# A change to a kernel

A Trainium2 kernel in Tile. Each change is traced through the code before it is run; then its result is given, and at the end why.

## The kernel

This version passes the check below.

~~~python
from contextlib import ExitStack
import concourse.bass as bass
import concourse.tile as tile
from concourse import mybir
from concourse._compat import with_exitstack
from concourse.masks import make_identity
F32 = mybir.dt.float32
I32 = mybir.dt.int32
AF = mybir.ActivationFunctionType
ALU = mybir.AluOpType
AX = mybir.AxisListType
PSUM = bass.MemoryType.PSUM
DRAM = bass.MemoryType.DRAM
P = 128
WIN = 4
KIN = 112
MOUT = 104
JC = 64
JZ = 16
JP = 8
JQ = 4
JS = 32
HB = 8
GN_EPS = 1e-5
LN_EPS = 1e-6
_NAMES = [
    "src_mask", "norm_scale", "norm_bias", "Wl", "bl", "Wr", "br", "Wlg", "blg", "Wrg", "brg",
    "Wog", "bog", "out_norm_scale", "out_norm_bias", "Wo", "bo",
]
def col(v: bass.AP) -> bass.AP:
    return v.rearrange("(p o) -> p o", o=1)
def row(v: bass.AP) -> bass.AP:
    return v.rearrange("(o n) -> o n", o=1)
def mid(v: bass.AP, n: int) -> bass.AP:
    p, c = v.shape
    return v.unsqueeze(1).broadcast_to([p, n, c])
def last(v: bass.AP, n: int) -> bass.AP:
    p, c = v.shape
    return v.unsqueeze(2).broadcast_to([p, c, n])
class Block:
    def __init__(self, o: int, n: int):
        self.o = o
        self.m = min(MOUT, n - o)
        self.s = max(0, min(o - WIN, n - KIN))
        self.off = o - self.s
@with_exitstack
def tile_two_banded_layers(
    ctx: ExitStack,
    tc: tile.TileContext,
    x: bass.AP,
    layers: list,
    out: bass.AP,
):
    nc = tc.nc
    _, L, _, D = x.shape
    H = layers[0]["Wl"].shape[1]
    x, out = x[0], out[0]
    G = D // 2
    blocks = [Block(o, L) for o in range(0, L, MOUT)]
    n_chunks = L // JC
    const = ctx.enter_context(tc.tile_pool(name="const", bufs=1))
    dram = ctx.enter_context(tc.tile_pool(name="dram", bufs=1, space=DRAM))
    ps = ctx.enter_context(tc.tile_pool(name="ps", bufs=4, space=PSUM))
    ps2 = ctx.enter_context(tc.tile_pool(name="ps2", bufs=2, space=PSUM))
    mid_x = dram.tile([L, L, D], F32, name="mid_x")
    ident = const.tile([P, P], F32, name="ident")
    make_identity(nc, ident)
    avg = const.tile([P, P], F32, name="avg")
    nc.vector.memset(avg, 1.0 / P)
    ones_row = const.tile([1, P], F32, name="ones_row")
    nc.vector.memset(ones_row, 1.0)
    half = const.tile([P, JC], F32, name="half")
    nc.vector.memset(half, -0.5)
    def one_bank():
        return ps.tile([P, 512], F32, tag="ps", name="bank")
    def two_banks():
        return ps2.tile([P, JQ, 2 * H], F32, tag="ps2", name="banks")
    def power(o: bass.AP, v: bass.AP):
        p, n = v.shape
        nc.gpsimd.tensor_tensor(o, v, half[:p, :n], ALU.pow)
    def load_layer(i: int, w: dict, tmp) -> dict:
        r = {}
        raw = tmp.tile([D, 5 * H], F32, tag="raw", name=f"raw{i}")
        brow = tmp.tile([1, 5 * H], F32, tag="brow", name=f"brow{i}")
        for n, nm in enumerate(("r", "rg", "l", "lg", "og")):
            nc.sync.dma_start(raw[:, n * H : (n + 1) * H], w[f"W{nm}"])
            nc.sync.dma_start(brow[:, n * H : (n + 1) * H], row(w[f"b{nm}"]))
        ns = tmp.tile([D, 1], F32, tag="ns", name=f"ns{i}")
        nb = tmp.tile([D, 1], F32, tag="nb", name=f"nb{i}")
        nc.sync.dma_start(ns, col(w["norm_scale"]))
        nc.sync.dma_start(nb, col(w["norm_bias"]))
        aug = const.tile([D + 1, 5 * H], F32, tag=f"aug{i}", name=f"aug{i}")
        nc.vector.tensor_scalar(aug[:D, :], raw, ns, None, ALU.mult)
        for lo, hi in ((0, 4 * H), (4 * H, 5 * H)):
            pb = one_bank()
            nc.tensor.matmul(pb[:1, : hi - lo], lhsT=nb, rhs=raw[:, lo:hi], start=True, stop=True)
            nc.vector.tensor_tensor(brow[:, lo:hi], pb[:1, : hi - lo], brow[:, lo:hi], ALU.add)
        nc.sync.dma_start(aug[D : D + 1, :], brow)
        r["right"], r["left"], r["gate"] = aug[:, : 2 * H], aug[:, 2 * H : 4 * H], aug[:, 4 * H :]
        r["Wo"] = const.tile([H, D], F32, tag=f"Wo{i}", name=f"Wo{i}")
        nc.sync.dma_start(r["Wo"], w["Wo"])
        for k, nm in (("os", "out_norm_scale"), ("ob", "out_norm_bias")):
            r[k] = const.tile([H, 1], F32, tag=f"{k}{i}", name=f"{k}{i}")
            nc.sync.dma_start(r[k], col(w[nm]))
        bo = tmp.tile([1, D], F32, tag="bo", name=f"bo{i}")
        nc.sync.dma_start(bo, row(w["bo"]))
        mi = tmp.tile([1, L], I32, tag="mi", name=f"mi{i}")
        nc.sync.dma_start(mi, w["src_mask"])
        mf = tmp.tile([1, L], F32, tag="mf", name=f"mf{i}")
        nc.vector.tensor_copy(mf, mi)
        pb = one_bank()
        nc.tensor.matmul(pb[:, :D], lhsT=ones_row, rhs=bo, start=True, stop=True)
        r["add"] = const.tile([P, D], F32, tag=f"add{i}", name=f"add{i}")
        nc.vector.tensor_copy(r["add"], pb[:, :D])
        pb = one_bank()
        nc.tensor.matmul(pb[:, :L], lhsT=ones_row, rhs=mf, start=True, stop=True)
        r["m"] = const.tile([P, L], F32, tag=f"m{i}", name=f"m{i}")
        nc.vector.tensor_copy(r["m"], pb[:, :L])
        return r
    def spread(o: bass.AP, v: bass.AP):
        nc.vector.tensor_copy(o.rearrange("p (g t) -> p g t", t=2), last(v, 2))
    ga = const.tile([P, D], F32, name="ga")
    gb = const.tile([P, D], F32, name="gb")
    mu0 = const.tile([P, D], F32, name="mu0")
    def group_affine(mean: bass.AP, var: bass.AP, pool):
        rs = pool.tile([P, G], F32, name="g_rs")
        nc.vector.tensor_scalar(rs, var, GN_EPS, None, ALU.add)
        power(rs, rs)
        sh = pool.tile([P, G], F32, name="g_sh")
        nc.vector.scalar_tensor_tensor(sh, mean, -1.0, rs, ALU.mult, ALU.mult)
        spread(ga, rs)
        spread(gb, sh)
    def input_stats():
        flat = x.rearrange("h w c -> (h w) c").rearrange("(p n) c -> p n c", p=P)
        per = L * L // P
        nt = min(128, per)
        n_t = per // nt
        sub = max(1, 2 * nt // 512)
        with tc.tile_pool(name="gnx", bufs=3) as gx, tc.tile_pool(name="gns", bufs=1) as gs:
            st = gs.tile([P, G, n_t, 6], F32, name="gn_st")
            for t in range(n_t):
                xt = gx.tile([P, nt, D], F32, name="gn_x")
                nc.sync.dma_start(xt, flat[:, t * nt : (t + 1) * nt, :])
                for g in range(G):
                    nc.vector.bn_stats(st[:, g, t, :], xt[:, :, 2 * g : 2 * g + 2])
            mv = gs.tile([P, G, 2], F32, name="gn_mv")
            for g in range(G):
                nc.vector.bn_aggr(mv[:, g, :], st[:, g, :, :].rearrange("p t s -> p (t s)"))
            pm = one_bank()
            mean = gs.tile([P, G], F32, name="gn_mean")
            nc.vector.tensor_copy(mean, mv[:, :, 0])
            nc.tensor.matmul(pm[:, :G], lhsT=avg, rhs=mean, start=True, stop=True)
            tot = gs.tile([P, G], F32, name="gn_tot")
            nc.vector.tensor_copy(tot, pm[:, :G])
            dev = gs.tile([P, G], F32, name="gn_dev")
            nc.vector.tensor_tensor(dev, mean, tot, ALU.subtract)
            nc.vector.tensor_tensor(dev, dev, dev, ALU.mult)
            nc.vector.tensor_tensor(dev, dev, mv[:, :, 1], ALU.add)
            pv = one_bank()
            nc.tensor.matmul(pv[:, :G], lhsT=avg, rhs=dev, start=True, stop=True)
            var = gs.tile([P, G], F32, name="gn_var")
            nc.vector.tensor_copy(var, pv[:, :G])
            spread(mu0, tot)
            group_affine(tot, var, gs)
    with tc.tile_pool(name="setup", bufs=1) as tmp:
        par = [load_layer(i, w, tmp) for i, w in enumerate(layers)]
    input_stats()
    nc.vector.tensor_tensor(par[0]["add"], par[0]["add"], mu0, ALU.subtract)
    nc.vector.tensor_tensor(par[1]["add"], par[1]["add"], mu0, ALU.add)
    keep = ctx.enter_context(tc.tile_pool(name="keep", bufs=1))
    A = keep.tile([P, H, MOUT], F32, name="A")
    R = keep.tile([P, H, JC], F32, name="R")
    O = keep.tile([P, JC, H], F32, name="O")
    zT = [keep.tile([D + 1, JP // 2, 2, KIN], F32, name=f"zT{i}") for i in range(2)]
    for t in zT:
        nc.vector.memset(t[D : D + 1, :, :, :], 1.0)
    sum1 = keep.tile([P, JP * D], F32, name="sum1")
    sum2 = keep.tile([P, JP * D], F32, name="sum2")
    nc.gpsimd.memset(sum1, 0.0)
    nc.gpsimd.memset(sum2, 0.0)
    band = keep.tile([P, MOUT], F32, name="band")
    gpool = ctx.enter_context(tc.tile_pool(name="gates", bufs=JC // JQ + 2))
    xp = ctx.enter_context(tc.tile_pool(name="xp", bufs=2))
    xo = ctx.enter_context(tc.tile_pool(name="xo", bufs=2))
    wk = ctx.enter_context(tc.tile_pool(name="wk", bufs=2))
    w1 = ctx.enter_context(tc.tile_pool(name="w1", bufs=1))
    sm = ctx.enter_context(tc.tile_pool(name="sm", bufs=2))
    state = {"zT": 0}
    def normalised(src: bass.AP, blk: Block, j0: int, n: int):
        z = xp.tile([KIN, JZ, D], F32, tag="z", name="z")[:, :n, :]
        nc.sync.dma_start(z, src[blk.s : blk.s + KIN, j0 : j0 + n, :])
        nc.gpsimd.tensor_tensor(z, z, mid(ga[:KIN], n), ALU.mult)
        nc.gpsimd.tensor_tensor(z, z, mid(gb[:KIN], n), ALU.add)
        mean = sm.tile([KIN, JZ], F32, tag="z_m", name="z_m")[:, :n]
        nc.vector.tensor_reduce(mean, z, AX.X, ALU.add)
        nc.vector.tensor_scalar(mean, mean, 1.0 / D, None, ALU.mult)
        nc.gpsimd.tensor_tensor(z, z, last(mean, D), ALU.subtract)
        sq = w1.tile([KIN, JZ, D], F32, tag="sq", name="sq")[:, :n, :]
        nc.scalar.activation(sq, z, AF.Square)
        rs = sm.tile([KIN, JZ], F32, tag="z_r", name="z_r")[:, :n]
        nc.vector.tensor_reduce(rs, sq, AX.X, ALU.add)
        nc.vector.tensor_scalar(rs, rs, 1.0 / D, LN_EPS, ALU.mult, ALU.add)
        power(rs, rs)
        nc.vector.tensor_tensor(z, z, last(rs, D), ALU.mult)
        return z
    def transposed(z: bass.AP, j: int):
        t = zT[state["zT"]]
        state["zT"] ^= 1
        pt = one_bank()
        for k in range(JP // 2):
            nc.tensor.transpose(
                pt[:, k * KIN : (k + 1) * KIN],
                z[:, j + 2 * k : j + 2 * k + 2, :].rearrange("p j c -> p (j c)"),
                ident[:KIN, :KIN],
            )
        pt = pt[:, : JP // 2 * KIN].rearrange("q (k p) -> q k p", p=KIN)
        for e in range(2):
            nc.scalar.copy(t[:D, :, e, :], pt[e * D : (e + 1) * D])
        return t.rearrange("c k e p -> c (k e) p")
    def gated(t: bass.AP, j: int, w: bass.AP):
        pr = two_banks()
        for q in range(JQ):
            nc.tensor.matmul(pr[:KIN, q, :], lhsT=t[:, j + q, :], rhs=w, start=True, stop=True)
        sg = wk.tile([KIN, JQ, H], F32, tag="sg", name="sg")
        nc.scalar.activation(sg, pr[:KIN, :, H:], AF.Sigmoid)
        return pr[:KIN, :, :H], sg
    def build_A(src: bass.AP, w: dict, mask: bass.AP, blk: Block):
        mi = sm.tile([KIN, 1], I32, tag="mcol_i", name="mcol_i")
        nc.sync.dma_start(mi, mask[0, blk.s : blk.s + KIN].rearrange("(p o) -> p o", o=1))
        mc = sm.tile([KIN, 1], F32, tag="mcol", name="mcol")
        nc.vector.tensor_copy(mc, mi)
        b = band[:KIN, : blk.m]
        nc.vector.tensor_scalar(b, w["m"][:KIN, blk.o : blk.o + blk.m], mc, mc, ALU.mult, ALU.mult)
        for sign in (1, -1):
            nc.gpsimd.affine_select(
                out=b, in_=b, pattern=[[-sign, blk.m]], base=WIN - sign * blk.off,
                channel_multiplier=sign, compare_op=ALU.is_ge, fill=0.0,
            )
        steps = [(j, min(JZ, blk.m - j)) for j in range(0, blk.m, JZ)]
        nxt = normalised(src, blk, blk.o, steps[0][1])
        for k, (j0, n) in enumerate(steps):
            z = nxt
            if k + 1 < len(steps):
                nxt = normalised(src, blk, blk.o + steps[k + 1][0], steps[k + 1][1])
            for j in range(0, n, JP):
                t = transposed(z, j)
                for q in range(0, JP, JQ):
                    i = j0 + j + q
                    v, sg = gated(t, q, w["left"])
                    nc.gpsimd.tensor_tensor(sg, sg, last(b[:, i : i + JQ], H), ALU.mult)
                    nc.vector.tensor_tensor(
                        A[:KIN, :, i : i + JQ].rearrange("p h i -> p i h"), v, sg, ALU.mult
                    )
                yield
    def project(src: bass.AP, w: dict, blk: Block, c: int, first, gates: list):
        nxt = first
        for j0 in range(0, JC, JZ):
            z = nxt
            if j0 + JZ < JC:
                nxt = normalised(src, blk, c * JC + j0 + JZ, JZ)
            for j in range(0, JZ, JP):
                t = transposed(z, j)
                for q in range(0, JP, JQ):
                    v, sg = gated(t, q, w["right"])
                    jr = j0 + j + q
                    nc.vector.tensor_tensor(
                        R[:KIN, :, jr : jr + JQ].rearrange("p h j -> p j h"), v, sg, ALU.mult
                    )
                    pg = one_bank()[:, : JQ * blk.m].rearrange("h (j p) -> h j p", p=blk.m)
                    nc.tensor.matmul(
                        pg, lhsT=w["gate"], rhs=t[:, q : q + JQ, blk.off : blk.off + blk.m],
                        start=True, stop=True,
                    )
                    g = gpool.tile([H, JQ * MOUT], F32, tag="gate", name="gate")[:, : JQ * blk.m]
                    nc.scalar.activation(g, pg.rearrange("h j p -> h (j p)"), AF.Sigmoid)
                    gates.append(g)
                yield
    def mix(blk: Block):
        for h0 in range(0, H, HB):
            pb = one_bank()[: blk.m, :].rearrange("i (h j) -> i h j", j=JC)
            for h in range(HB):
                nc.tensor.matmul(
                    pb[:, h, :], lhsT=A[:KIN, h0 + h, : blk.m], rhs=R[:KIN, h0 + h, :],
                    start=True, stop=True,
                )
            o = O[: blk.m, :, h0 : h0 + HB].rearrange("i j h -> i h j")
            if h0 // HB % 2:
                nc.scalar.copy(o, pb)
            else:
                nc.vector.tensor_copy(o, pb)
    def finish(src: bass.AP, dst: bass.AP, w: dict, blk: Block, c: int, gates: list, stats: bool):
        m = blk.m
        rows = slice(blk.o, blk.o + m)
        for j1 in range(0, JC, JS):
            st = sm.tile([MOUT, JS, 6], F32, tag="o_st", name="o_st")[:m]
            for j in range(JS):
                nc.vector.bn_stats(st[:, j, :], O[:m, j1 + j, :])
            jm = slice(c * JC + j1, c * JC + j1 + JS)
            nm = sm.tile([MOUT, JS], F32, tag="o_nm", name="o_nm")[:m]
            df = sm.tile([MOUT, JS], F32, tag="o_df", name="o_df")[:m]
            rs = sm.tile([MOUT, JS], F32, tag="o_rs", name="o_rs")[:m]
            nc.vector.tensor_tensor(nm, st[:, :, 1], st[:, :, 4], ALU.add)
            nc.vector.tensor_scalar(nm, nm, -0.5, None, ALU.mult)
            nc.vector.tensor_tensor(df, st[:, :, 1], st[:, :, 4], ALU.subtract)
            nc.vector.tensor_tensor(df, df, df, ALU.mult)
            nc.vector.tensor_tensor(rs, st[:, :, 2], st[:, :, 5], ALU.add)
            nc.vector.scalar_tensor_tensor(rs, df, H / 4.0, rs, ALU.mult, ALU.add)
            nc.vector.scalar_tensor_tensor(rs, rs, 1.0 / H, w["m"][:m, jm], ALU.mult, ALU.mult)
            nc.vector.tensor_tensor(rs, rs, w["m"][:m, jm], ALU.mult)
            nc.vector.tensor_scalar(rs, rs, LN_EPS, None, ALU.add)
            power(rs, rs)
            nc.vector.tensor_tensor(rs, rs, w["m"][:m, jm], ALU.mult)
            for j2 in range(0, JS, JZ):
                jx = c * JC + j1 + j2
                xr = xo.tile([MOUT, JZ, D], F32, tag="xr", name="xr")[:m]
                nc.sync.dma_start(xr, src[rows, jx : jx + JZ, :])
                nc.gpsimd.tensor_tensor(xr, xr, mid(w["add"][:m], JZ), ALU.add)
                for j3 in range(0, JZ, JP):
                    po = one_bank()[:m, :].rearrange("i (j c) -> i j c", c=D)
                    for q in range(0, JP, JQ):
                        j = j2 + j3 + q
                        pt = one_bank()[:, : JQ * m]
                        for k in range(JQ):
                            oj = O[:m, j1 + j + k, :]
                            nc.gpsimd.tensor_scalar(
                                oj, oj, nm[:, j + k : j + k + 1], rs[:, j + k : j + k + 1],
                                ALU.add, ALU.mult,
                            )
                            nc.tensor.transpose(pt[:, k * m : (k + 1) * m], oj, ident[:m, :m])
                        zh = wk.tile([H, JQ * MOUT], F32, tag="zh", name="zh")[:, : JQ * m]
                        nc.scalar.activation(zh, pt, AF.Identity, bias=w["ob"], scale=w["os"])
                        nc.vector.tensor_tensor(zh, zh, gates[(j1 + j) // JQ], ALU.mult)
                        for k in range(JQ):
                            nc.tensor.matmul(
                                po[:, q + k, :], lhsT=zh[:, k * m : (k + 1) * m], rhs=w["Wo"],
                                start=True, stop=True,
                            )
                    xj = xr[:, j3 : j3 + JP, :]
                    nc.vector.tensor_tensor(xj, po, xj, ALU.add)
                    if stats:
                        f = xj.rearrange("i j c -> i (j c)")
                        s2 = w1.tile([MOUT, JP * D], F32, tag="s2", name="s2")[:m]
                        nc.scalar.activation(s2, f, AF.Square)
                        nc.gpsimd.tensor_tensor(sum1[:m], sum1[:m], f, ALU.add)
                        nc.gpsimd.tensor_tensor(sum2[:m], sum2[:m], s2, ALU.add)
                    if j3 + JP == JZ:
                        nc.sync.dma_start(dst[rows, jx : jx + JZ, :], xr)
                    yield
    def together(*streams):
        live = list(streams)
        while live:
            for s in list(live):
                if next(s, live) is live:
                    live.remove(s)
    def after(*streams):
        for s in streams:
            yield from s
    def layer(src: bass.AP, dst: bass.AP, w: dict, mask: bass.AP, stats: bool):
        work = [(b, c) for b in blocks for c in range(n_chunks)]
        todo = None
        for k in range(len(work) + 1):
            streams, gates = [], []
            if todo:
                streams.append(finish(src, dst, w, *todo, stats))
            if k < len(work):
                blk, c = work[k]
                parts = [build_A(src, w, mask, blk)] if c == 0 else []
                if c:
                    first = state["first"]
                else:
                    first = None
                def rest(blk=blk, c=c, first=first, gates=gates):
                    f = normalised(src, blk, c * JC, JZ) if first is None else first
                    yield from project(src, w, blk, c, f, gates)
                streams.append(after(*parts, rest()))
            together(*streams)
            if k < len(work):
                if k + 1 < len(work) and work[k + 1][1]:
                    state["first"] = normalised(src, blk, (c + 1) * JC, JZ)
                mix(blk)
                todo = (blk, c, gates)
    def mid_stats():
        tot = sm.tile([P, 2, D], F32, tag="t_tot", name="t_tot")
        for i, s in enumerate((sum1, sum2)):
            nc.vector.tensor_reduce(
                tot[:, i, :], s.rearrange("p (j c) -> p c j", c=D), AX.X, ALU.add
            )
        gr = sm.tile([P, 2 * G], F32, tag="t_gr", name="t_gr")
        nc.vector.tensor_reduce(
            gr, tot.rearrange("p i (g t) -> p (i g) t", t=2), AX.X, ALU.add
        )
        pm = one_bank()
        nc.tensor.matmul(pm[:, : 2 * G], lhsT=avg, rhs=gr, start=True, stop=True)
        ev = sm.tile([P, 2 * G], F32, tag="t_ev", name="t_ev")
        nc.vector.tensor_scalar(ev, pm[:, : 2 * G], P / (2.0 * L * L), None, ALU.mult)
        var = sm.tile([P, G], F32, tag="t_var", name="t_var")
        nc.vector.tensor_tensor(var, ev[:, :G], ev[:, :G], ALU.mult)
        nc.vector.tensor_tensor(var, ev[:, G:], var, ALU.subtract)
        nc.vector.tensor_scalar(var, var, 0.0, None, ALU.max)
        group_affine(ev[:, :G], var, sm)
    layer(x, mid_x, par[0], layers[0]["src_mask"], True)
    mid_stats()
    layer(mid_x, out, par[1], layers[1]["src_mask"], False)
_INS = ["x"] + [f"L{i}_conv_{n}" for i in range(2) for n in _NAMES]
def build(arrays):
    import concourse.bacc as _bacc
    nc = _bacc.Bacc("TRN2", target_bir_lowering=False, num_devices=1)
    aps = {}
    for name in _INS:
        a = arrays[f"in_{name}_dram"]
        aps[name] = nc.dram_tensor(
            f"in_{name}_dram", a.shape, mybir.dt.from_np(a.dtype), kind="ExternalInput"
        ).ap()
    out = nc.dram_tensor("out_0_dram", aps["x"].shape, F32, kind="ExternalOutput").ap()
    layers = [{n: aps[f"L{i}_conv_{n}"] for n in _NAMES} for i in range(2)]
    with tile.TileContext(nc) as tc:
        tile_two_banded_layers(tc, aps["x"], layers, out)
    return nc
def kernel(**inputs):
    import numpy as _np
    from concourse.bass_utils import run_bass_kernel_spmd as _run
    arrays = {f"in_{n}_dram": _np.ascontiguousarray(inputs[n]) for n in _INS}
    nc = build(arrays)
    r = _run(nc, [arrays], core_ids=[0])
    return r.results[0]["out_0_dram"]
~~~

## The check

Each version is built for the chip and then run in the instruction-level simulator with its race detector on. The run must end, and the outputs must be finite and agree with the reference within bounds. A version can fail by a data race, a semaphore race, a deadlock, NaN or inf, wrong values, a read of memory that it has not written, or a refusal by the build. The simulator fills memory that was never written with NaN and refuses most reads of bytes that still belong to an earlier tile. Tile gives a tile its slot at its first write; tiles of one tag take their slots in the order in which the code first writes them, while other ready work may be reordered; a deadlock over slots is found when the kernel is built.

## Change 1, to the kernel above

~~~diff
--- before.py
+++ after.py
@@ -59,6 +59,7 @@
     blocks = [Block(o, L) for o in range(0, L, MOUT)]
     n_chunks = L // JC
     const = ctx.enter_context(tc.tile_pool(name="const", bufs=1))
+    sm = ctx.enter_context(tc.tile_pool(name="sm", bufs=2))
     dram = ctx.enter_context(tc.tile_pool(name="dram", bufs=1, space=DRAM))
     ps = ctx.enter_context(tc.tile_pool(name="ps", bufs=4, space=PSUM))
     ps2 = ctx.enter_context(tc.tile_pool(name="ps2", bufs=2, space=PSUM))
@@ -69,15 +70,20 @@
     nc.vector.memset(avg, 1.0 / P)
     ones_row = const.tile([1, P], F32, name="ones_row")
     nc.vector.memset(ones_row, 1.0)
-    half = const.tile([P, JC], F32, name="half")
-    nc.vector.memset(half, -0.5)
     def one_bank():
         return ps.tile([P, 512], F32, tag="ps", name="bank")
     def two_banks():
         return ps2.tile([P, JQ, 2 * H], F32, tag="ps2", name="banks")
-    def power(o: bass.AP, v: bass.AP):
+    def rsqrt(o: bass.AP, v: bass.AP):
         p, n = v.shape
-        nc.gpsimd.tensor_tensor(o, v, half[:p, :n], ALU.pow)
+        t = sm.tile([P, JS], F32, tag="rsqrt", name="rsqrt")[:p, :n]
+        ti = t.bitcast(I32)
+        nc.vector.tensor_scalar(ti, v.bitcast(I32), 1, None, ALU.arith_shift_right)
+        nc.vector.tensor_scalar(o.bitcast(I32), ti, -1.0, float(0x5F3759DF), ALU.mult, ALU.add)
+        for _ in range(4):
+            nc.vector.tensor_tensor(t, o, o, ALU.mult)
+            nc.vector.scalar_tensor_tensor(t, t, -0.5, v, ALU.mult, ALU.mult)
+            nc.vector.scalar_tensor_tensor(o, t, 1.5, o, ALU.add, ALU.mult)
     def load_layer(i: int, w: dict, tmp) -> dict:
         r = {}
         raw = tmp.tile([D, 5 * H], F32, tag="raw", name=f"raw{i}")
@@ -124,8 +130,9 @@
     mu0 = const.tile([P, D], F32, name="mu0")
     def group_affine(mean: bass.AP, var: bass.AP, pool):
         rs = pool.tile([P, G], F32, name="g_rs")
-        nc.vector.tensor_scalar(rs, var, GN_EPS, None, ALU.add)
-        power(rs, rs)
+        ve = pool.tile([P, G], F32, name="g_ve")
+        nc.vector.tensor_scalar(ve, var, GN_EPS, None, ALU.add)
+        rsqrt(rs, ve)
         sh = pool.tile([P, G], F32, name="g_sh")
         nc.vector.scalar_tensor_tensor(sh, mean, -1.0, rs, ALU.mult, ALU.mult)
         spread(ga, rs)
@@ -184,8 +191,9 @@
     xo = ctx.enter_context(tc.tile_pool(name="xo", bufs=2))
     wk = ctx.enter_context(tc.tile_pool(name="wk", bufs=2))
     w1 = ctx.enter_context(tc.tile_pool(name="w1", bufs=1))
-    sm = ctx.enter_context(tc.tile_pool(name="sm", bufs=2))
     state = {"zT": 0}
+    def steps(n: int):
+        return [(j, min(JZ, n - j)) for j in range(0, n, JZ)]
     def normalised(src: bass.AP, blk: Block, j0: int, n: int):
         z = xp.tile([KIN, JZ, D], F32, tag="z", name="z")[:, :n, :]
         nc.sync.dma_start(z, src[blk.s : blk.s + KIN, j0 : j0 + n, :])
@@ -197,10 +205,11 @@
         nc.gpsimd.tensor_tensor(z, z, last(mean, D), ALU.subtract)
         sq = w1.tile([KIN, JZ, D], F32, tag="sq", name="sq")[:, :n, :]
         nc.scalar.activation(sq, z, AF.Square)
+        var = sm.tile([KIN, JZ], F32, tag="z_v", name="z_v")[:, :n]
         rs = sm.tile([KIN, JZ], F32, tag="z_r", name="z_r")[:, :n]
-        nc.vector.tensor_reduce(rs, sq, AX.X, ALU.add)
-        nc.vector.tensor_scalar(rs, rs, 1.0 / D, LN_EPS, ALU.mult, ALU.add)
-        power(rs, rs)
+        nc.vector.tensor_reduce(var, sq, AX.X, ALU.add)
+        nc.vector.tensor_scalar(var, var, 1.0 / D, LN_EPS, ALU.mult, ALU.add)
+        rsqrt(rs, var)
         nc.vector.tensor_tensor(z, z, last(rs, D), ALU.mult)
         return z
     def transposed(z: bass.AP, j: int):
@@ -224,7 +233,7 @@
         sg = wk.tile([KIN, JQ, H], F32, tag="sg", name="sg")
         nc.scalar.activation(sg, pr[:KIN, :, H:], AF.Sigmoid)
         return pr[:KIN, :, :H], sg
-    def build_A(src: bass.AP, w: dict, mask: bass.AP, blk: Block):
+    def build_A(zs, w: dict, mask: bass.AP, blk: Block):
         mi = sm.tile([KIN, 1], I32, tag="mcol_i", name="mcol_i")
         nc.sync.dma_start(mi, mask[0, blk.s : blk.s + KIN].rearrange("(p o) -> p o", o=1))
         mc = sm.tile([KIN, 1], F32, tag="mcol", name="mcol")
@@ -236,12 +245,8 @@
                 out=b, in_=b, pattern=[[-sign, blk.m]], base=WIN - sign * blk.off,
                 channel_multiplier=sign, compare_op=ALU.is_ge, fill=0.0,
             )
-        steps = [(j, min(JZ, blk.m - j)) for j in range(0, blk.m, JZ)]
-        nxt = normalised(src, blk, blk.o, steps[0][1])
-        for k, (j0, n) in enumerate(steps):
-            z = nxt
-            if k + 1 < len(steps):
-                nxt = normalised(src, blk, blk.o + steps[k + 1][0], steps[k + 1][1])
+        for j0, n in steps(blk.m):
+            z = next(zs)
             for j in range(0, n, JP):
                 t = transposed(z, j)
                 for q in range(0, JP, JQ):
@@ -252,13 +257,10 @@
                         A[:KIN, :, i : i + JQ].rearrange("p h i -> p i h"), v, sg, ALU.mult
                     )
                 yield
-    def project(src: bass.AP, w: dict, blk: Block, c: int, first, gates: list):
-        nxt = first
-        for j0 in range(0, JC, JZ):
-            z = nxt
-            if j0 + JZ < JC:
-                nxt = normalised(src, blk, c * JC + j0 + JZ, JZ)
-            for j in range(0, JZ, JP):
+    def project(zs, w: dict, blk: Block, gates: list):
+        for j0, n in steps(JC):
+            z = next(zs)
+            for j in range(0, n, JP):
                 t = transposed(z, j)
                 for q in range(0, JP, JQ):
                     v, sg = gated(t, q, w["right"])
@@ -288,64 +290,73 @@
                 nc.scalar.copy(o, pb)
             else:
                 nc.vector.tensor_copy(o, pb)
+    def out_stats(w: dict, blk: Block, j0: int, jx: int):
+        m = blk.m
+        st = sm.tile([MOUT, JS, 6], F32, tag="o_st", name="o_st")[:m]
+        for j in range(JS):
+            nc.vector.bn_stats(st[:, j, :], O[:m, j0 + j, :])
+        nm = sm.tile([MOUT, JS], F32, tag="o_nm", name="o_nm")[:m]
+        df = sm.tile([MOUT, JS], F32, tag="o_df", name="o_df")[:m]
+        va = sm.tile([MOUT, JS], F32, tag="o_va", name="o_va")[:m]
+        rs = sm.tile([MOUT, JS], F32, tag="o_rs", name="o_rs")[:m]
+        nc.vector.tensor_tensor(nm, st[:, :, 1], st[:, :, 4], ALU.add)
+        nc.vector.tensor_scalar(nm, nm, -0.5, None, ALU.mult)
+        nc.vector.tensor_tensor(df, st[:, :, 1], st[:, :, 4], ALU.subtract)
+        nc.vector.tensor_tensor(df, df, df, ALU.mult)
+        nc.vector.tensor_tensor(va, st[:, :, 2], st[:, :, 5], ALU.add)
+        nc.vector.scalar_tensor_tensor(va, df, H / 4.0, va, ALU.mult, ALU.add)
+        mj = w["m"][:m, jx : jx + JS]
+        nc.vector.scalar_tensor_tensor(va, va, 1.0 / H, mj, ALU.mult, ALU.mult)
+        nc.vector.tensor_tensor(va, va, mj, ALU.mult)
+        nc.vector.tensor_scalar(va, va, LN_EPS, None, ALU.add)
+        rsqrt(rs, va)
+        nc.vector.tensor_tensor(rs, rs, mj, ALU.mult)
+        return nm, rs
     def finish(src: bass.AP, dst: bass.AP, w: dict, blk: Block, c: int, gates: list, stats: bool):
         m = blk.m
         rows = slice(blk.o, blk.o + m)
-        for j1 in range(0, JC, JS):
-            st = sm.tile([MOUT, JS, 6], F32, tag="o_st", name="o_st")[:m]
-            for j in range(JS):
-                nc.vector.bn_stats(st[:, j, :], O[:m, j1 + j, :])
-            jm = slice(c * JC + j1, c * JC + j1 + JS)
-            nm = sm.tile([MOUT, JS], F32, tag="o_nm", name="o_nm")[:m]
-            df = sm.tile([MOUT, JS], F32, tag="o_df", name="o_df")[:m]
-            rs = sm.tile([MOUT, JS], F32, tag="o_rs", name="o_rs")[:m]
-            nc.vector.tensor_tensor(nm, st[:, :, 1], st[:, :, 4], ALU.add)
-            nc.vector.tensor_scalar(nm, nm, -0.5, None, ALU.mult)
-            nc.vector.tensor_tensor(df, st[:, :, 1], st[:, :, 4], ALU.subtract)
-            nc.vector.tensor_tensor(df, df, df, ALU.mult)
-            nc.vector.tensor_tensor(rs, st[:, :, 2], st[:, :, 5], ALU.add)
-            nc.vector.scalar_tensor_tensor(rs, df, H / 4.0, rs, ALU.mult, ALU.add)
-            nc.vector.scalar_tensor_tensor(rs, rs, 1.0 / H, w["m"][:m, jm], ALU.mult, ALU.mult)
-            nc.vector.tensor_tensor(rs, rs, w["m"][:m, jm], ALU.mult)
-            nc.vector.tensor_scalar(rs, rs, LN_EPS, None, ALU.add)
-            power(rs, rs)
-            nc.vector.tensor_tensor(rs, rs, w["m"][:m, jm], ALU.mult)
-            for j2 in range(0, JS, JZ):
-                jx = c * JC + j1 + j2
-                xr = xo.tile([MOUT, JZ, D], F32, tag="xr", name="xr")[:m]
-                nc.sync.dma_start(xr, src[rows, jx : jx + JZ, :])
-                nc.gpsimd.tensor_tensor(xr, xr, mid(w["add"][:m], JZ), ALU.add)
-                for j3 in range(0, JZ, JP):
-                    po = one_bank()[:m, :].rearrange("i (j c) -> i j c", c=D)
-                    for q in range(0, JP, JQ):
-                        j = j2 + j3 + q
-                        pt = one_bank()[:, : JQ * m]
-                        for k in range(JQ):
-                            oj = O[:m, j1 + j + k, :]
-                            nc.gpsimd.tensor_scalar(
-                                oj, oj, nm[:, j + k : j + k + 1], rs[:, j + k : j + k + 1],
-                                ALU.add, ALU.mult,
-                            )
-                            nc.tensor.transpose(pt[:, k * m : (k + 1) * m], oj, ident[:m, :m])
-                        zh = wk.tile([H, JQ * MOUT], F32, tag="zh", name="zh")[:, : JQ * m]
-                        nc.scalar.activation(zh, pt, AF.Identity, bias=w["ob"], scale=w["os"])
-                        nc.vector.tensor_tensor(zh, zh, gates[(j1 + j) // JQ], ALU.mult)
-                        for k in range(JQ):
-                            nc.tensor.matmul(
-                                po[:, q + k, :], lhsT=zh[:, k * m : (k + 1) * m], rhs=w["Wo"],
-                                start=True, stop=True,
-                            )
-                    xj = xr[:, j3 : j3 + JP, :]
-                    nc.vector.tensor_tensor(xj, po, xj, ALU.add)
-                    if stats:
-                        f = xj.rearrange("i j c -> i (j c)")
-                        s2 = w1.tile([MOUT, JP * D], F32, tag="s2", name="s2")[:m]
-                        nc.scalar.activation(s2, f, AF.Square)
-                        nc.gpsimd.tensor_tensor(sum1[:m], sum1[:m], f, ALU.add)
-                        nc.gpsimd.tensor_tensor(sum2[:m], sum2[:m], s2, ALU.add)
-                    if j3 + JP == JZ:
-                        nc.sync.dma_start(dst[rows, jx : jx + JZ, :], xr)
-                    yield
+        def with_bias(j0: int):
+            xr = xo.tile([MOUT, JZ, D], F32, tag="xr", name="xr")[:m]
+            nc.sync.dma_start(xr, src[rows, c * JC + j0 : c * JC + j0 + JZ, :])
+            nc.gpsimd.tensor_tensor(xr, xr, mid(w["add"][:m], JZ), ALU.add)
+            return xr
+        nxt = with_bias(0)
+        for j0 in range(0, JC, JP):
+            if j0 % JS == 0:
+                nm, rs = out_stats(w, blk, j0, c * JC + j0)
+                yield
+            if j0 % JZ == 0:
+                xr = nxt
+                if j0 + JZ < JC:
+                    nxt = with_bias(j0 + JZ)
+            po = one_bank()[:m, :].rearrange("i (j c) -> i j c", c=D)
+            for q in range(0, JP, JQ):
+                pt = one_bank()[:, : JQ * m]
+                for k in range(JQ):
+                    j = j0 + q + k
+                    oj, js = O[:m, j, :], slice(j % JS, j % JS + 1)
+                    nc.vector.tensor_scalar(oj, oj, nm[:, js], rs[:, js], ALU.add, ALU.mult)
+                    nc.tensor.transpose(pt[:, k * m : (k + 1) * m], oj, ident[:m, :m])
+                zh = wk.tile([H, JQ * MOUT], F32, tag="zh", name="zh")[:, : JQ * m]
+                nc.scalar.activation(zh, pt, AF.Identity, bias=w["ob"], scale=w["os"])
+                nc.vector.tensor_tensor(zh, zh, gates[(j0 + q) // JQ], ALU.mult)
+                for k in range(JQ):
+                    nc.tensor.matmul(
+                        po[:, q + k, :], lhsT=zh[:, k * m : (k + 1) * m], rhs=w["Wo"],
+                        start=True, stop=True,
+                    )
+            xj = xr[:, j0 % JZ : j0 % JZ + JP, :]
+            nc.vector.tensor_tensor(xj, po, xj, ALU.add)
+            if stats:
+                f = xj.rearrange("i j c -> i (j c)")
+                s2 = w1.tile([MOUT, JP * D], F32, tag="s2", name="s2")[:m]
+                nc.scalar.activation(s2, f, AF.Square)
+                nc.gpsimd.tensor_tensor(sum1[:m], sum1[:m], f, ALU.add)
+                nc.gpsimd.tensor_tensor(sum2[:m], sum2[:m], s2, ALU.add)
+            if j0 % JZ + JP == JZ:
+                jx = c * JC + j0 + JP - JZ
+                nc.sync.dma_start(dst[rows, jx : jx + JZ, :], xr)
+            yield
     def together(*streams):
         live = list(streams)
         while live:
@@ -355,30 +366,28 @@
     def after(*streams):
         for s in streams:
             yield from s
+    def inputs(src: bass.AP):
+        want = []
+        for b in blocks:
+            want += [(b, b.o + j, n) for j, n in steps(b.m)]
+            want += [(b, c * JC + j, n) for c in range(n_chunks) for j, n in steps(JC)]
+        z = normalised(src, *want[0])
+        for w in want[1:]:
+            nxt = normalised(src, *w)
+            yield z
+            z = nxt
+        yield z
     def layer(src: bass.AP, dst: bass.AP, w: dict, mask: bass.AP, stats: bool):
-        work = [(b, c) for b in blocks for c in range(n_chunks)]
-        todo = None
-        for k in range(len(work) + 1):
-            streams, gates = [], []
-            if todo:
-                streams.append(finish(src, dst, w, *todo, stats))
-            if k < len(work):
-                blk, c = work[k]
-                parts = [build_A(src, w, mask, blk)] if c == 0 else []
-                if c:
-                    first = state["first"]
-                else:
-                    first = None
-                def rest(blk=blk, c=c, first=first, gates=gates):
-                    f = normalised(src, blk, c * JC, JZ) if first is None else first
-                    yield from project(src, w, blk, c, f, gates)
-                streams.append(after(*parts, rest()))
-            together(*streams)
-            if k < len(work):
-                if k + 1 < len(work) and work[k + 1][1]:
-                    state["first"] = normalised(src, blk, (c + 1) * JC, JZ)
-                mix(blk)
-                todo = (blk, c, gates)
+        zs = inputs(src)
+        last_chunk = iter(())
+        for b in blocks:
+            for c in range(n_chunks):
+                gates = []
+                parts = [build_A(zs, w, mask, b)] if c == 0 else []
+                together(after(*parts, project(zs, w, b, gates)), last_chunk)
+                mix(b)
+                last_chunk = finish(src, dst, w, b, c, gates, stats)
+        together(last_chunk)
     def mid_stats():
         tot = sm.tile([P, 2, D], F32, tag="t_tot", name="t_tot")
         for i, s in enumerate((sum1, sum2)):
~~~

### Trace

1. The diff in order.
 - Pool `sm` (bufs=2) opens earlier.
 - `half` and `power` go. `rsqrt` comes, using `sm` tag `rsqrt`, [P, 32] fp32.
 - `group_affine` gains `g_ve`; `normalised` gains `z_v`.
 - `steps` becomes a function. `build_A` and `project` take z from a generator `zs`.
 - `out_stats` is split out, with a new tag `o_va`.
 - `finish` prefetches `xr`, moves the O scaling to VectorE, and gains a `yield` after each `out_stats`.
 - `inputs` runs ahead through the z tiles (tag `z`, 2 slots).
 - `layer` calls `together(project..., last_chunk)`, with the producer first. The old order put `finish` first.

2. Sizes. `po` has `c=D` in 512 columns with JP=8, so D=64. `two_banks` is 4·2H fp32 in two 2 KiB banks (1024 values), which suits H=128, as does `mix`. L is not printed, but KIN=112 and chunks of 64 point to at least 128, so `n_chunks` is at least 2.

3. `rsqrt`: is each operand legal, and is the arithmetic right?
 - Widths: n is 32 (G), 16 at most (`z_v`), or 32 (JS), so [P, 32] holds them.
 - The shift reads `v` as int32 and writes `ti`. Then `-1.0*ti + float(0x5F3759DF)` runs in fp32 and is written as int32. The Trainium skill says VectorE integers are exact only below 2^24, so the seed is rounded by about 64 in the bit pattern, which is tiny.
 - Each of four rounds computes t=o², t=-0.5·t·v, o=(t+1.5)·o, which is Newton's step. From an error near 3% it converges to fp32 accuracy.
 - `v` must survive the call. The callers pass `ve`, `var` and `va`, each distinct from `rs`. All are positive after the eps is added. This closes.

4. Space, per partition.
 - `keep`: 53248+32768+32768+7168+4096+416 = 130464.
 - Gates: 18·1664 = 29952. `xp` and `xo`: 16384. `wk`: 7424. `w1`: 6144.
 - `const`: 8576+8L. `sm`: about 6400.
 - At L=256 the sum is 207392 and at L=512 it is 209440, against about 208 KiB. It fits. Net growth is only 640 bytes.

5. Does `zs` hand out the right tiles? `want` lists `steps(b.m)` at `b.o+j`, then all chunks, for each block. `layer` consumes in that same order. For 104 rows the A steps are 16·6 and 8, seven in all, then four per chunk. On each `next`, the third tile is written only after every transpose of the first has been issued, so two slots suffice. In layer 2 the first `normalised` comes after `mid_stats` has rewritten `ga` and `gb`. No fault here.

6. O and `xr`. `mix(b)` is issued after `together` has drained the previous `finish`, so O is not overwritten ahead of its readers in code order. `nxt = with_bias(j0+JZ)` takes the second `xr` slot; the third is asked for at j0=32, after the first store was issued at j0=8. The O scaling on VectorE has [m,1] fp32 scalars and SBUF operands, which is legal.

7. Gates: can the producer outrun the slots? `gpool` has `bufs=JC // JQ + 2` = 18 slots of tag `gate`. `project` makes two gates per yield, so 8 yields per chunk. `finish` reads two per working yield, but it now has 10 yields, because `out_stats` yields at j0=0 and j0=32. Number chunk 0's gates g1..g16. In the call for c=1, `parts` is empty and `project` goes first:
 - Round 1: P writes g17, g18, the last free slots. F does `with_bias(0)` and stats, and reads no gate.
 - Round 2: P wants g19, g20, which need g1, g2. F (j0=0) reads g1, g2.
 - Rounds 3 to 5: P wants g21..g26, which need g3..g8. F at j0=8, 16, 24 reads g3..g8.
 - Round 6: P wants g27, g28, which need g9, g10. F does only stats for j0=32.
 - Round 7: P wants g29, g30, which need g11, g12. F (j0=32) first reads g9, g10.

8. Rounds 2 to 5: does a producer placed ahead of its releasing reader already stop the kernel? In round 2 the two sigmoids into g19, g20 wait, so their `pg` banks stay held: 2 of the 4 slots of tag `ps`. F's j0=0 then first writes `pt` in a third bank. `zh` is built and `nc.vector.tensor_tensor(zh, zh, gates[...], ALU.mult)` reads g1, which frees a slot for g19. Ready work may pass the waiting sigmoid, so this round moves.

9. Round 6 into 7: the same question with two producers ahead.
 - g27 and g28 wait for g9 and g10. Their `pg` banks are held, because `nc.scalar.activation(g, pg..., AF.Sigmoid)` is the reader that frees each one: 2 of 4.
 - F in round 6 issues no reader of g9.
 - P in round 7 calls `transposed`, whose `pt` takes a third bank and gives it back after two `nc.scalar.copy`. Then two more `pg` tiles, for g29 and g30, are first written. Their sigmoids come behind g27 and g28 in the tag's order, so they are stuck too: 4 of 4 banks.
 - F in round 7 needs a bank for `pt = one_bank()[:, : JQ * m]` before its transpose, `zh` and the multiply that reads g9. That `pt` is first written after the four `pg` tiles in tag order.
 - No bank frees until g27 is written; g27 needs g9's slot; g9's only reader needs a bank.

10. Can anything break the cycle? The readers of g1..g8 are all spent on g19..g26, and g17, g18 took the spare pair. `ps2` is a separate pool with tag `ps2`. `mix`, which also uses `ps`, is issued after `together` and lies behind. Reordering cannot move F's `pt` ahead of the earlier `pg` tiles of its own tag. The cycle stands for any L with two chunks.

11. Old code for comparison: `finish` went first and each of its yields consumed two gates, so each pair was read before the pair reusing its slots was written. That lead is gone.

12. Weighing: the arithmetic, the space and the z stream hold. The slot cycle among `gate` (18) and `ps` (4) is certain on every schedule that keeps first writes per tag in code order, and it appears at chunk 1 of the first block, while the kernel is built. The forecast is a deadlock.

Verdict before the run: it deadlocks (chance of passing: 5 in 100).

### Result

The version deadlocked.

~~~text
DeadlockException: Deadlock detected!
Tile mcol_33691 (needed by I-33692, InstTensorCopy from kernel.py::240) is waiting for a slot of tag 'mcol' (without tag= or offset=, a tile's tag is its name) of pool 'sm' (bufs=2); all of that tag's slots are held by mcol_17055, mcol_25373.
Tile mcol_i_50081 (needed by I-50082, InstDMACopy from kernel.py::238) is waiting for a slot of tag 'mcol_i' (without tag= or offset=, a tile's tag is its name) of pool 'sm' (bufs=2); all of that tag's slots are held by mcol_i_33689, mcol_i_42401.
Tile z_2903 (needed by I-2904, InstDMACopy from kernel.py::199) is waiting for a slot of tag 'z' (without tag= or offset=, a tile's tag is its name) of pool 'xp' (bufs=2); all of that tag's slots are held by z_2301, z_2494.
Tile gate_2418 (needed by I-2419, InstActivation from kernel.py::277) is waiting for a slot of tag 'gate' (without tag= or offset=, a tile's tag is its name) of pool 'gates' (bufs=18); all of that tag's slots are held by gate_1634, gate_1646, gate_1665, gate_1677, gate_1726, gate_1738, gate_1757, gate_1769, gate_1978, gate_1990, gate_2074, gate_2086, gate_2176, gate_2188, gate_2246, gate_2258, gate_2348, gate_2360.
Tile xr_2964 (needed by I-2965, InstDMACopy from kernel.py::320) is waiting for a slot of tag 'xr' (without tag= or offset=, a tile's tag is its name) of pool 'xo' (bufs=2); all of that tag's slots are held by xr_2260, xr_2555.
Tile bank_2559 (needed by I-2561, InstMatmult from kernel.py::339) is waiting for a slot of tag 'ps' of pool 'ps' (bufs=4); all of that tag's slots are held by bank_2416, bank_2428, bank_2539, bank_2551.
If the tiles on a line above must be live at the same time, raise bufs= for their tag or give some of them another tag.
  line 432, in kernel: nc = build(arrays)
  line 425, in build: with tile.TileContext(nc) as tc:
~~~

## Trying a fix

Steps 7, 9 and 10 found this: gate_2418 waits on 18 held slots, and bank_2559 at line 339 on four held banks, two being bank_2416 and bank_2428. The added `yield` after `out_stats` delays the gate reader; without it, each old pair is read one round before reuse.

~~~diff
--- before.py
+++ after.py
@@ -325,5 +325,4 @@
             if j0 % JS == 0:
                 nm, rs = out_stats(w, blk, j0, c * JC + j0)
-                yield
             if j0 % JZ == 0:
                 xr = nxt
~~~

Every round of `finish` now reads two gates. Round r of `project` writes two gates that reuse the pair read in round r-1, while round 1 has the two spare slots, so 18 suffice with the producer still first. Banks are all consumed before each `yield`. No space is added. The remaining risk is a fault hidden behind the deadlock, such as the integer seed of `rsqrt`. Chance of passing: 88 in 100.

The patched version passed the check.

The two runs differ in that line alone, so with the producer first the slot cycle needs the extra `yield` without a gate read. The pass also shows that no fault behind it fails the check; the patched version was not run on a chip. The patch cures the fault for the check and keeps the producer first. It gives up one interleaving point: statistics and the first eight columns of each half chunk now share a trip of `finish`.

## Why change 1 failed

Tiles of one tag are first written in code order. The last reader that frees a gate's slot must therefore not depend on a slot of another tag which is released only once the waiting gate has been written.

Before the change, `finish` went first and every trip read two gates, so each pair was read before `project` reused its slots. The change took away both protections: the order, and the match of two gates read for two written. With the producer first, a match on every trip still leaves the reader one trip ahead, and the two spare slots cover the first trip.

On a chip. The build stops while the instructions are being ordered, so no program exists and nothing reaches a chip.

The trace in hindsight. Steps 7 and 9 decided it, and the result settles that reordering did not break the cycle. Step 6 is false at "the third is asked for at j0=32": `with_bias(0)` and `with_bias(16)` take the first two tiles, and the third, `with_bias(32)`, is asked for at j0=16. It still follows the first store at j0=8, so the finding stands. Step 2's D, H and L rest on inference, since shapes are not printed, but the cycle needs only two or more chunks. The patched version's pass bears out, for the check, the arithmetic and space of steps 3 and 4.

To carry over. When a change reorders interleaved generators or adds a trip that consumes nothing, count, trip by trip, the slots the producer holds in every shared tag before the freeing reader gets its own slot.
